# A change to a kernel

A Trainium2 kernel in raw Bass. Each change is traced through the code before it is run; then its result is given, and at the end why.

## The inputs

From the reference program:

~~~python
kernel_name = 'mk_perceiver_d1_seqx_r4_95a5ed'
~~~

The reference program's inputs, by name, type and shape:

~~~text
x: float32 [32, 64, 256]
ctx_1024: float32 [32, 256, 256]
L0_attn_W_in: float32 [256, 4256]
L0_attn_conv_w: float32 [2176, 1, 4]
L0_attn_conv_b: float32 [2176]
L0_attn_A_log: float32 [32]
L0_attn_D_param: float32 [32]
L0_attn_dt_bias: float32 [32]
L0_attn_norm_w: float32 [2048]
L0_attn_W_out: float32 [2048, 256]
L0_ffn_gate_W: float32 [256, 8]
L0_ffn_W1: float32 [8, 256, 128]
L0_ffn_b1: float32 [8, 128]
L0_ffn_W2: float32 [8, 128, 256]
L0_ffn_b2: float32 [8, 256]
L0_ffn_Ws1: float32 [256, 128]
L0_ffn_bs1: float32 [128]
L0_ffn_Ws2: float32 [128, 256]
L0_ffn_bs2: float32 [256]
L0_ffn_route_scale: float32 []
~~~

## The kernel

This version passes the check below. Parts that the changes do not touch are left out, as marked.

~~~python
from contextlib import ExitStack
import concourse.bass as bass
from concourse import mybir
F32 = mybir.dt.float32
F16 = mybir.dt.float16
F32R = mybir.dt.float32r
ALU = mybir.AluOpType
ACT = mybir.ActivationFunctionType
AX_X = mybir.AxisListType.X
P = 128
NB, T, D = 32, 64, 256
S = 256
KC = D // P
NT = NB * T // P
PAIR = P // T
EPS = 1e-5
BLOCKS = 4
BI = S // BLOCKS
CHUNK = 4
SLOTS = T + CHUNK * (BLOCKS - 1)
CHUNKS = SLOTS // CHUNK
TABLE = 80
BIG = 1e30
GT = 4
NG = NT // GT
GB = GT * PAIR
GN = GT * P
HEADS, HD, NS, TAPS = 32, 64, 64, 4
INNER = HEADS * HD
CT = INNER // P
PROJ = 2 * INNER + 2 * NS + HEADS
E, H = 8, 128
ER = 3
REST = PROJ - 2 * INNER
PIECE = 512
IN_PIECES = KC * (2 * INNER // PIECE)
PIECES = IN_PIECES + 1 + E + 1
RAW = 4
LR = 2
PAD = TAPS - 1
RING = 3
CR = 4
N_W = 16
CHAIN_D = 68
def perceiver(nc, x, ctx_rows, W_in, conv_w, conv_b, A_log, D_param, dt_bias, norm_w, W_out,
# ... lines 46 to 49 left out
    dist = nc.dram_tensor("distances", (NB, T, S), F32, kind="Internal").ap()
    w_low = nc.dram_tensor("w_low", (CT, P, 2, KC, P), F32, kind="Internal").ap()
    e_upper = nc.dram_tensor("e_upper", (P, E + 1, 2, D), F32, kind="Internal").ap()
    e_lower = nc.dram_tensor("e_lower", (E + 1, P, 2, D), F32, kind="Internal").ap()
    dist_rows = dist.rearrange("b j i -> (b j) i")
    with ExitStack() as ctx:
        def sb(name, shape, dt=F32):
            return ctx.enter_context(nc.sbuf_tensor(name, shape, dt))
        def sem(name):
            return ctx.enter_context(nc.semaphore(name))
        bank = [ctx.enter_context(nc.psum_tensor(f"bank{i}", [P, 512], F32)) for i in range(8)]
        p_x, p_z, p_t, p_s, p_y0, p_y1, p_o0, p_o1 = bank
        ident = sb("ident", [P, P])
# ... lines 63 to 90 left out
        X = sb("X", [P, NT, D])
# ... lines 92 to 128 left out
        class Chain:
            def __init__(self, engine, sem_):
                self.engine, self.sem, self.base, self.n = engine, sem_, 0, 0
            def link(self, ins, bare=False):
                ins.then_inc(self.sem, 1)
                self.n += 1
                self.engine.wait_ge(self.sem, self.base + self.n)
                if bare:
                    self.engine.memset(spare[:, :], 0.0)
            def enter(self, i, per):
                self.start, self.per = self.base + self.n, per
                self.base, self.n = self.start + i * per, 0
            def leave(self, count):
                assert self.n == self.per, (self.n, self.per)
                self.base, self.n = self.start + count * self.per, 0
        def wait(engine, sem_, value):
            if not isinstance(value, int) or value > 0:
                engine.wait_ge(sem_, value)
        def carrier(pe, psum):
            pe.matmul(psum[:, 0:1], lhsT=ones16[:, :], rhs=ones16[:, 0:1], start=True, stop=True)
        inner = ExitStack()
        with inner:
            def tb(name, shape, dt=F32):
                return inner.enter_context(nc.sbuf_tensor(name, shape, dt))
# ... lines 153 to 168 left out
            R = tb("R", [P, SLOTS + 1, BI + 1])
# ... lines 170 to 183 left out
            def piece_views(i):
                raw_piece, upper, lower = slot[:, i % RAW, :], slot[:, RAW + i % 2, :], slot[:, RAW + 2 + i % 2, :]
                if i < IN_PIECES:
                    c, o = piece_columns(i)
                    return raw_piece, w_in[:, c, o:o + PIECE], lower
                if i == IN_PIECES:
                    raw_piece = raw_piece[:, 0:KC * REST].rearrange("p (c n) -> p c n", c=KC)
                    return raw_piece, w_in[:, :, 2 * INNER:PROJ], w_rest[:, :, :]
                return raw_piece, upper.bitcast(F32R), lower
            def piece_columns(i):
                return i % KC, i // KC * PIECE
            def loads(i):
                return 1 if i <= IN_PIECES else 2
            def stores(i):
                return 1 if i < IN_PIECES else 0 if i == IN_PIECES else 2
            def total(count, i, ring):
                return sum(count(k) for k in range(i % ring, i + 1, ring))
            a_it = NT // CR
            def ahead(engine, fetch, finish):
                def tiles(it, last=False):
                    for k in range(CR):
                        n = it * CR + k
                        if not (last and k == CR - 1):
                            fetch(n + 1, (k + 1) % CR, it + (k + 1) // CR)
                        finish(n, k)
                fetch(0, 0, 0)
                tiles(0)
                with engine.Fori(1, a_it - 1) as it:
                    tiles(it)
                tiles(a_it - 1, last=True)
            def stores_before(n, par):
                return (n - par) * 8
            with nc.Block() as block:
# ... lines 217 to 266 left out
                def _(sp):
                    sp.dma_start(X[:, :, :], x_rows).then_inc(s_x, 16)
                    def load(n, k, before):
                        wait(sp, ctx_in[k], before * 16)
                        wait(sp, a_c_t, (n - CR + 1) * 2)
                        wait(sp, a_mm, n - CR + 1)
                        sp.dma_start(cr[:, k], ctx_tiles[:, bass.ds(n * PAIR, PAIR)]).then_inc(ctx_in[k], 16)
                    def weights():
                        def ld(dst, src):
                            sp.dma_start(dst, src, allow_slow_non_contiguous=True).then_inc(s_w, 16)
                            return 1
# ... lines 278 to 296 left out
                    def store(n, par):
                        wait(sp, a_root, n + 1)
                        sp.dma_start(dist_rows[bass.ds(n * P, P), :], ds[:, par, :]).then_inc(dist_out[par], 16)
                    for k in range(CR):
                        load(k, k, 0)
# ... lines 302 to 325 left out
                def _(v):
# ... lines 327 to 337 left out
                    def normalise(n, par):
                        wait(v, a_x_t, n - 1)
                        wait(v, a_sq, n - 1)
                        v.tensor_scalar(xn[:, par, :], X[:, bass.ds(n, 1), :].rearrange("p o d -> p (o d)"),
                                        mv_a[:, bass.ds(n, 1), 0:1].rearrange("p o d -> p (o d)"),
                                        rs_a[:, bass.ds(n, 1)], ALU.subtract, ALU.mult).then_inc(a_rows_t, 1)
                    def fetch(n, k, inside):
                        par = k % 2
                        for b in range(PAIR):
# ... lines 347 to 350 left out
                            if b == 0:
# ... lines 352 to 354 left out
                                for h in range(2):
                                    ins = v.tensor_tensor_reduce(sqd[:, h, :], cr[:, k, 0, h, :], cr[:, k, 0, h, :], 1.0, 0.0,
                                                                 ALU.mult, ALU.add, aa[:, k, 0, h:h + 1])
                                ins.then_inc(a_aa, 1)
                        if not isinstance(n, int) or n + 1 < NT:
                            normalise(n + 1, 1 - par)
                    def clamp(n, k):
                        par = k % 2
                        v.wait_ge(a_mm, n + 1)
                        v.wait_ge(a_sq, n + 1)
                        wait(v, a_root, n - 1)
                        v.tensor_scalar(dd[:, par, :], bank[4 + par][:, 0:S], bb[:, bass.ds(n, 1)], 0.0,
                                        ALU.add, ALU.max).then_inc(a_clamp, 1)
                    normalise(0, 0)
                    ahead(v, fetch, clamp)
                    v.wait_ge(s_const, 1)
                    def do(ins):
                        ins.then_inc(dve_done, 1)
                        ch.n += 1
                        return ch.n
                    def need(count):
                        v.wait_ge(dve_done, count)
# ... lines 377 to 449 left out
                def _(act):
# ... lines 451 to 453 left out
                    def fetch(n, k, inside):
                        par = k % 2
                        act.wait_ge(a_rows_t, n + 1)
                        wait(act, a_sq, n)
                        act.activation(sq[:, :], xn[:, par, :], ACT.Square, accum_out=bb[:, bass.ds(n, 1)]).then_inc(a_sq, 1)
                        act.wait_ge(a_x_t, n + 1)
                        wait(act, a_mm, n - 1)
# ... lines 461 to 465 left out
                        for h in range(2):
                            ins = act.activation(sqd[:, 2 + h, :], cr[:, k, 1, h, :], ACT.Square, accum_out=aa[:, k, 1, h:h + 1])
                        ins.then_inc(a_aa_act, 1)
                    def root(n, k):
                        par = k % 2
                        act.wait_ge(a_clamp, n + 1)
                        wait(act, dist_out[par], stores_before(n, par))
                        act.activation(ds[:, par, :], dd[:, par, :], ACT.Sqrt).then_inc(a_root, 1)
                    ahead(act, fetch, root)
                    def load_piece(i):
# ... lines 476 to 520 left out
                def _(pe):
                    pe.wait_ge(s_const, 1)
                    def fetch(n, k, inside):
# ... lines 524 to 526 left out
                        for c in range(KC):
                            mm = pe.transpose(bank[par][:, P * c:P * c + P], xn[:, par, P * c:P * c + P], ident[:, :])
                        mm.then_inc(a_x_t, 1)
                        pe.wait_ge(ctx_in[k], inside * 16 + 16)
                        for b in range(PAIR):
                            wait(pe, a_c, n * 2 - 2 + b + 1)
                            for c in range(KC):
                                for h in range(2):
                                    mm = pe.transpose(bank[2 + b][:, S * c + P * h:S * c + P * h + P],
                                                      cr[:, k, b, h, P * c:P * c + P], ident[:, :])
                            mm.then_inc(a_c_t, 1)
                    def products(n, k):
# ... lines 539 to 543 left out
                        for b in range(PAIR):
                            pe.wait_ge(a_c, n * 2 + b + 1)
                            q = slice(T * b, T * b + T)
                            for c in range(KC):
                                pe.matmul(bank[4 + par][q, 0:S], lhsT=xt[:, par, c, q], rhs=ct_t[:, par, b, c, :],
                                          start=(c == 0), stop=False)
                            for h in range(2):
                                mm = pe.matmul(bank[4 + par][q, P * h:P * h + P],
                                               lhsT=aa[:, k, b, h:h + 1].broadcast_to([P, T]), rhs=ident[:, :],
                                               start=False, stop=(h == 1))
                        mm.then_inc(a_mm, 1)
                    ahead(pe, fetch, products)
        def buf(name, shape, dt=F32):
            return sb("d_" + name, shape, dt)
        w_e = sb("w_e", [P, E + 1, 2, D], F32R)
        xg = buf("xg", [P, GT, D])
        U = xg[:, :, :].rearrange("p (h q) d -> p h (q d)", h=2)
        XT = buf("XT", [P, KC, GN], F32R)
# ... lines 562 to 575 left out
        BC = bc_acc
        zth = buf("zth", [P, 2, GN])
        bc_th = zth[0:NS].rearrange("p j (q t) -> p j q t", t=T)
        G = buf("G", [P, GT, T])
        with ExitStack() as experts_phase:
            def shared(name):
                return experts_phase.enter_context(nc.sbuf_tensor("d_" + name, [P, 2, GN], F32R))
            XF = shared("XF")
            XF_low = shared("XF_low")
            hh_up = shared("hh_up")
            hh_low = shared("hh_low")
        acc = buf("acc", [P, 2, GB, T])
        decay = buf("decay", [P, 2, GT, 2, T])
        M = buf("M", [P, 2, GT, 2, T])
        y1 = buf("y1", [P, 2, GN])
        raw = buf("raw", [P, 2, GB, T + PAD])
        bc_raw = raw[0:NS]
        th = buf("th", [P, 2, GN])
        xc = buf("xc", [P, RING, GN])
        zs = buf("zs", [P, RING, GN])
        xd = buf("xd", [P, 2, GT, 2, HD])
        steps = buf("steps", [P, 2, 2 * GT, 2, T], F32R)
        yg = buf("yg", [P, 2, GN])
        ysq = buf("ysq", [P, 2, GN])
        accq = buf("accq", [P, GN])
        e_g = buf("e_g", [P, GT, E])
        sc = buf("sc", [P, GT, E])
        cnt = buf("cnt", [P, GT, E])
        tot = buf("tot", [P, GT])
        gate = buf("gate", [P, GT, E + 1])
        gT = bc_th[0:E + 1, 0].rearrange("p q t -> p (q t)")
        hh = th
        mask = xc[:, 0:2].rearrange("p h (b t) -> p h b t", t=T)
        cmp_, cmp2 = [xd[:, k, 0:GT // 2].rearrange("p q h d -> p (q h d)").rearrange("p (q e f) -> p q e f", e=E, f=E)
                      for k in range(2)]
        names = ("d_const pads spread mask_ready expanded ln_var ln_sd ln_rows ln_t ln_xt_a ln_xt_v dt_logit dt_neg dt_ln "
                 "dt_ready bc_proj bc_in bc_conv bc_tanh bc_ready g_mm g_ready x_proj z_proj x_acc conv_done th_done "
                 "xc_done zth_done zs_done x_t xd_done r_done seg e_done m_done y_mm y_done yg_done sq_done accq_done "
                 "o_mm ssq r_sd logits sig gate_ready gate_t gt_ready h_mm h_done h_up h_low f_mm f_acc d_chain out_done act_link").split()
        sm = {n: sem("d_" + n) for n in names}
        tile_in = [sem(f"tile_in{k}") for k in range(LR)]
        expert_in = [sem(f"expert_in{k}") for k in range(ER)]
        assert (E + 1) % ER == 0 and CT % LR == 0
        AL = "p (q t) -> p q t"
        SHARE = E
        order = [SHARE] + list(range(E))
        PER_F = 2 + GT * E
        x_ch = lambda c: INNER + P * c
        z_ch = lambda c: P * c
        PE_PARTS = (1, 1, 1, 0, 0, 0, 0, 0, 0)
        ACT_PARTS = (0, 1, 1, 0, 1, 0, 1, 0, 0)
        DVE_PARTS = (1, 1, 0, 0, 1, 0, 1, 0, 0)
        def groups(engine, prepare, mamba, experts, chain=None, per=0):
            for _ in prepare(0):
                pass
            mamba(0)
            with engine.Fori(1, NG) as g:
                if chain:
                    chain.enter(g - 1, per)
                parts = prepare(g)
                experts(g - 1, parts)
                for _ in parts:
                    pass
                mamba(g)
                if chain:
                    chain.leave(NG - 1)
            experts(NG - 1, iter(()))
        with nc.Block() as block:
            @block.sync
            def _(sp):
                for k in range(CR):
                    sp.dma_start(cr[:, k], ctx_tiles[:, PAIR * k:PAIR * k + PAIR]).then_inc(ctx_in[k], 16)
                sp.dma_start(w_e[:, :, :, :].bitcast(F32), e_upper).then_inc(s_we, 16)
                def context(g):
                    for k in range(CR):
                        sp.wait_ge(sm["expanded"], (g - 1) * GT + k + 1)
                        sp.dma_start(cr[:, k], ctx_tiles[:, bass.ds((g * GT + k) * PAIR, PAIR)]).then_inc(ctx_in[k], 16)
                def finished(g):
                    sp.wait_ge(sm["f_acc"], (g + 1) * PER_F + 1)
                    sp.dma_start(out_rows[:, bass.ds(g * GT, GT), :], X[:, bass.ds(g * GT, GT), :]).then_inc(sm["out_done"], 16)
                def lower_halves(g, tiles, first=False):
                    for c in tiles:
                        if c >= LR or not first:
                            sp.wait_ge(sm["z_proj"], g * CT + c - LR + 1)
                        sp.dma_start(w_tile[:, c % LR].bitcast(F32), w_low[c]).then_inc(tile_in[c % LR], 16)
                def expert_halves(g, first=False):
                    for n in range(E + 1):
                        if n >= ER or not first:
                            sp.wait_ge(sm["f_mm"], g * (E + 1) + n - ER + 1)
                        sp.dma_start(e_tile[:, n % ER].bitcast(F32), e_lower[order[n]]).then_inc(expert_in[n % ER], 16)
                def feed(g, first=False, last=False):
                    if not last:
                        context(g + 1)
                    lower_halves(g, range(LR, LR + 1))
                    if not first:
                        finished(g - 1)
                    lower_halves(g, range(LR + 1, CT))
                    if not last:
                        lower_halves(g + 1, range(LR))
                    expert_halves(g, first)
# ... lines 676 to 683 left out
            def _(pe):
                pe.wait_ge(s_path, 1)
                pe.wait_ge(sm["d_const"], 1)
                def ln_transpose(g, u):
                    for t in range(GT):
                        pe.wait_ge(sm["ln_rows"], (g * 2 + u) * GT + t + 1)
                        for c in range(KC):
                            mm = pe.transpose(((p_t, p_s), (p_x, p_z))[u][c][:, P * t:P * t + P], xg[:, t, P * c:P * c + P], ident[:, :])
                    mm.then_inc(sm["ln_t"], 1)
                def split_products(psum, weights, tokens):
                    for k in range(KC):
                        w, x = weights(k), tokens(k)
                        pe.matmul(psum, lhsT=w[0], rhs=x[0], start=(k == 0), stop=False)
                        pe.matmul(psum, lhsT=w[0], rhs=x[1], start=False, stop=False)
                        mm = pe.matmul(psum, lhsT=w[1], rhs=x[0], start=False, stop=(k == KC - 1))
                    return mm
                def tokens(k):
                    return XT[:, k, :], XT_low[:, k, :]
                def prepare(g):
                    pe.matmul(p_t[:, :], lhsT=ones16[:, :], rhs=Hd[:, bass.ds(g * GB, GB), 1:T + 1], start=True, stop=True)
                    pe.matmul(p_s[:, :], lhsT=ones16[:, :], rhs=Hd[:, bass.ds(g * GB, GB), 0:T], start=True,
                              stop=True).then_inc(sm["spread"], 1)
                    yield
# ... lines 707 to 735 left out
                    yield
                def keep_warm(n):
                    for _ in range(n):
                        pe.matmul(p_y1[:, :], lhsT=later[:, :], rhs=XT[:, 0, :], start=True, stop=True)
                def output(g, c):
                    pe.wait_ge(sm["yg_done"], g * CT + c + 1)
                    for t in range(GT):
                        mm = pe.matmul((p_o0, p_o1)[t // 2][:, D * (t % 2):D * (t % 2) + D],
                                       lhsT=yg[:, c % 2, P * t:P * t + P], rhs=w_out[:, c, :],
                                       start=(c == 0 and t % 2 == 0), stop=(c == CT - 1), skip_group_check=True)
                    mm.then_inc(sm["o_mm"], 1)
                def mamba(g):
                    def project(c):
                        if c >= 1:
                            pe.wait_ge(sm["x_acc"], g * CT + c)
                        else:
                            wait(pe, sm["h_done"], g * (E + 1))
                        pe.wait_ge(tile_in[c % LR], (g * (CT // LR) + c // LR + 1) * 16)
                        mm = split_products(p_x[:, :], lambda k: (w_in[:, k, x_ch(c):x_ch(c) + P], w_tile[:, c % LR, 1, k, :]), tokens)
                        mm.then_inc(sm["x_proj"], 1)
                        if c >= 1:
                            pe.wait_ge(sm["zs_done"], g * CT + c)
                        mm = split_products(p_z[:, :], lambda k: (w_in[:, k, z_ch(c):z_ch(c) + P], w_tile[:, c % LR, 0, k, :]), tokens)
                        mm.then_inc(sm["z_proj"], 1)
                    def segments(c):
                        pe.wait_ge(sm["r_done"], g * CT + c + 1)
                        if c >= 1:
                            pe.wait_ge(sm["e_done"], g * CT + c)
                        else:
                            pe.wait_ge(sm["g_ready"], g + 1)
                        for half in range(2):
                            mm = pe.matmul(p_s[:, :], lhsT=later[:, :],
                                           rhs=steps[:, c % 2, GT * half:GT * half + GT].rearrange("p q h t -> p (q h t)"),
                                           start=(half == 0), stop=(half == 1))
                        mm.then_inc(sm["seg"], 1)
                    def turn(c):
                        pe.wait_ge(sm["xc_done"], g * CT + c + 1)
                        if c >= 1:
                            pe.wait_ge(sm["xd_done"], g * CT + c)
                        for t in range(GT):
                            mm = pe.transpose(p_t[:, P * t:P * t + P], xc[:, c % RING, P * t:P * t + P], ident[:, :])
                        mm.then_inc(sm["x_t"], 1)
                    def mix(c):
                        pe.wait_ge(sm["xd_done"], g * CT + c + 1)
                        pe.wait_ge(sm["m_done"], g * CT + c + 1)
                        if c >= 1:
                            pe.wait_ge(sm["y_done"], g * CT + c)
                        else:
                            pe.wait_ge(sm["f_acc"], g * PER_F + 1)
                        carrier(pe, p_y0)
                        for t in range(GT):
                            for b in range(PAIR):
                                q = slice(T * b, T * b + T)
                                for h in range(2):
                                    mm = pe.matmul((p_y0, p_y1)[b][HD * h:HD * h + HD, T * t:T * t + T],
                                                   lhsT=xd[q, c % 2, t, h, :], rhs=M[q, c % 2, t, h, :],
                                                   start=True, stop=True)
                        mm.then_inc(sm["y_mm"], 1)
                    def score():
                        for b in range(GB):
                            if b == 0:
                                pe.wait_ge(sm["bc_ready"], g * 2 + 2)
                                pe.wait_ge(sm["dt_ready"], g + 1)
                                carrier(pe, p_s)
                            mm = pe.matmul(p_s[T * (b % 2):T * (b % 2) + T, T * (b // 2):T * (b // 2) + T],
                                           lhsT=BC[:, 0, b, :], rhs=BC[:, 1, b, :], start=True, stop=True)
                        mm.then_inc(sm["g_mm"], 1)
                    for k in range(CT + 2):
                        if k < CT:
                            project(k)
                            if k == 0:
                                score()
                            segments(k)
                        if 1 <= k <= CT:
                            turn(k - 1)
                        if 2 <= k <= CT + 1:
                            mix(k - 2)
                        if 3 <= k <= CT:
                            output(g, k - 3)
                def experts(g, others):
                    next(others, None)
                    output(g, CT - 2)
                    output(g, CT - 1)
                    keep_warm(3)
                    pe.wait_ge(sm["accq_done"], g * CT + CT)
                    for t in range(GT):
                        mm = pe.matmul(p_y0[:, t:t + 1], lhsT=accq[:, P * t:P * t + P], rhs=ones[:, :], start=True, stop=True)
                    mm.then_inc(sm["ssq"], 1)
                    for _ in range(2):
                        next(others, None)
                    keep_warm(9)
                    ln_transpose(g, 1)
                    keep_warm(9)
                    pe.wait_ge(sm["ln_xt_a"], g * 2 + 2)
                    pe.wait_ge(sm["ln_xt_v"], g * 2 + 2)
                    for t in range(GT):
                        mm = split_products(p_y0[:, E * t:E * t + E],
                                            lambda k: (XF[:, k, P * t:P * t + P], XF_low[:, k, P * t:P * t + P]),
                                            lambda k: (w_gate_up[:, k, :], w_gate_low[:, k, :]))
                    mm.then_inc(sm["logits"], 1)
                    def hidden(n):
                        e = order[n]
                        if n >= 2:
                            pe.wait_ge(sm["h_done"], g * (E + 1) + n - 1)
                        pe.wait_ge(expert_in[n % ER], (g * ((E + 1) // ER) + n // ER + 1) * 16)
                        mm = split_products((p_x, p_z)[n % 2][:, :],
                                            lambda k: (w_e[:, e, 0, H * k:H * k + H], e_tile[:, n % ER, 0, H * k:H * k + H]),
                                            lambda k: (XF[:, k, :], XF_low[:, k, :]))
                        mm.then_inc(sm["h_mm"], 1)
                    def down(n):
                        e = order[n]
                        pe.wait_ge(sm["h_low"], g * (E + 1) + n + 1)
                        if n >= 2:
                            pe.wait_ge(sm["f_acc"], g * PER_F + 2 + GT * (n - 2) + 1)
                        if n == 0:
                            pe.wait_ge(sm["gt_ready"], g + 1)
                        for t in range(GT):
                            o = ((p_y0, p_y1), (p_o0, p_o1))[n % 2][t // 2][:, D * (t % 2):D * (t % 2) + D]
                            x = [half[:, n % 2, P * t:P * t + P] for half in (hh_up, hh_low)]
                            w = w_e[:, e, 1, :], e_tile[:, n % ER, 1, :]
                            pe.matmul(o, lhsT=x[0], rhs=w[0], start=True, stop=False)
                            pe.matmul(o, lhsT=x[0], rhs=w[1], start=False, stop=False)
                            mm = pe.matmul(o, lhsT=x[1], rhs=w[0], start=False, stop=(n > 0))
                            if n == 0:
                                mm = pe.matmul(o, lhsT=gT[:, P * t:P * t + P], rhs=b_2[:, :], start=False, stop=True)
                        mm.then_inc(sm["f_mm"], 1)
                    pe.wait_ge(s_we, 16)
                    hidden(0)
                    hidden(1)
                    keep_warm(4)
                    pe.wait_ge(sm["gate_ready"], g + 1)
                    for t in range(GT):
                        mm = pe.transpose(p_y1[0:E + 1, P * t:P * t + P], gate[:, t, :], ident[:, :])
                    mm.then_inc(sm["gate_t"], 1)
                    for n in range(E + 1):
                        down(n)
                        if n + 2 < E + 1:
                            hidden(n + 2)
                        for _ in range(PE_PARTS[n]):
                            next(others, None)
                groups(pe, prepare, mamba, experts)
            @block.scalar
            def _(act):
                act.wait_ge(sm["d_const"], 1)
                def ln_root(g, u):
                    act.wait_ge(sm["ln_var"], g * 2 + u + 1)
                    act.activation(sd[:, u, :], mv[:, u, :, 1], ACT.Sqrt, bias=eps1[:, :]).then_inc(sm["ln_sd"], 1)
                def ln_take(g, u):
                    act.wait_ge(sm["ln_t"], g * 2 + u + 1)
                    act.activation((XT, XF)[u][:, 0, :], (p_t, p_x)[u][:, :], ACT.Copy).then_inc(sm["ln_xt_a"], 1)
                def prepare(g):
                    ln_root(g, 0)
                    yield
                    ln_take(g, 0)
                    yield
                    act.wait_ge(sm["dt_neg"], g + 1)
                    act.activation(dtu[:, :, :], dtn[:, :, :], ACT.Exp).then_inc(sm["act_link"], 1)
                    act.wait_ge(sm["act_link"], g + 1)
                    act.activation(dtl[:, :, :], dtu[:, :, :], ACT.Ln, bias=ones[:, :]).then_inc(sm["dt_ln"], 1)
                    for j in range(2):
                        if j:
                            yield
                        act.wait_ge(sm["bc_proj"], g * 2 + j + 1)
                        pj = (p_s, p_t)[j][0:NS, :].rearrange(AL, t=T)
                        act.activation(bc_raw[:, j, :, PAD:], pj, ACT.Copy)
                        act.activation(bc_acc[:, j], pj, ACT.Identity, bias=cb_bc[:, j:j + 1],
                                       scale=cw_bc[:, j, PAD:TAPS]).then_inc(sm["bc_in"], 1)
                    yield
                    for j in range(2):
                        act.wait_ge(sm["bc_conv"], g * 2 + j + 1)
                        act.activation(bc_th[:, j], bc_acc[:, j], ACT.Tanh).then_inc(sm["bc_tanh"], 1)
                def mamba(g):
                    def take_x(c):
                        act.wait_ge(sm["x_proj"], g * CT + c + 1)
                        if c >= 2:
                            act.wait_ge(sm["conv_done"], g * CT + c - 1)
                        if c >= 2:
                            act.wait_ge(sm["xc_done"], g * CT + c - 1)
                        px = p_x[:, :].rearrange(AL, t=T)
                        act.activation(raw[:, c % 2, :, PAD:], px, ACT.Copy)
                        act.activation(acc[:, c % 2], px, ACT.Identity, bias=cb[:, c:c + 1],
                                       scale=cw[:, c, PAD:TAPS]).then_inc(sm["x_acc"], 1)
                    def tanh_z(c):
                        act.wait_ge(sm["z_proj"], g * CT + c + 1)
                        if c < 2:
                            act.wait_ge(sm["bc_ready"], g * 2 + c + 1)
                        if c >= 2:
                            act.wait_ge(sm["zs_done"], g * CT + c - 1)
                        act.activation(zth[:, c % 2], p_z[:, :], ACT.Tanh, scale=0.5).then_inc(sm["zth_done"], 1)
                    def decays(c):
                        act.wait_ge(sm["seg"], g * CT + c + 1)
                        if c >= 2:
                            act.wait_ge(sm["m_done"], g * CT + c - 1)
                        act.activation(decay[:, c % 2].rearrange("p q h t -> p (q h t)"), p_s[:, :],
                                       ACT.Exp).then_inc(sm["e_done"], 1)
                    def tanh_x(c):
                        act.wait_ge(sm["conv_done"], g * CT + c + 1)
                        if c >= 2:
                            act.wait_ge(sm["xc_done"], g * CT + c - 1)
                        act.activation(th[:, c % 2].rearrange(AL, t=T), acc[:, c % 2], ACT.Tanh).then_inc(sm["th_done"], 1)
                    def square(c):
                        act.wait_ge(sm["yg_done"], g * CT + c + 1)
                        if c >= 2:
                            act.wait_ge(sm["accq_done"], g * CT + c - 1)
                        act.activation(ysq[:, c % 2], yg[:, c % 2], ACT.Square).then_inc(sm["sq_done"], 1)
# ... lines 941 to 948 left out
                def experts(g, others):
# ... lines 950 to 957 left out
                    for n in range(E + 1):
# ... lines 959 to 961 left out
                        act.activation(hh[:, n % 2], (p_x, p_z)[n % 2][:, :], ACT.Gelu,
                                       bias=b_1[:, order[n]:order[n] + 1]).then_inc(sm["h_done"], 1)
                        act.wait_ge(sm["h_done"], g * (E + 1) + n + 1)
                        if n >= 2:
# ... lines 966 to 971 left out
            def _(pool):
                pool.memset(bc_raw[:, :, :, 0:PAD], 0.0).then_inc(sm["pads"], 1)
                pool.wait_ge(sm["pads"], 1)
                pool.memset(raw[:, :, :, 0:PAD], 0.0)
                pool.memset(gate[:, :, E:E + 1], 1.0).then_inc(sm["d_const"], 1)
                with pool.Fori(0, NG) as g:
                    pool.wait_ge(sm["dt_ready"], g + 1)
                    def make_steps(c):
                        if c >= 2:
                            pool.wait_ge(sm["seg"], g * CT + c - 1)
                        pool.tensor_tensor(steps[:, c % 2],
                                           da_s[:, :, 2 * c:2 * c + 2].rearrange("p q (h o) -> p q h o", o=1).broadcast_to([P, 2 * GT, 2, T]),
                                           tri[:, :].rearrange("p (a b t) -> p a b t", a=1, b=1).broadcast_to([P, 2 * GT, 2, T]),
                                           ALU.mult).then_inc(sm["r_done"], 1)
                    def make_mix(c):
                        pool.wait_ge(sm["e_done"], g * CT + c + 1)
                        if c == 0:
                            pool.wait_ge(sm["g_ready"], g + 1)
                        if c >= 2:
                            pool.wait_ge(sm["y_mm"], g * CT + c - 1)
                        pool.tensor_tensor(M[:, c % 2], decay[:, c % 2],
                                           G[:, :, :].rearrange("p q (o t) -> p q o t", o=1).broadcast_to([P, GT, 2, T]),
                                           ALU.mult).then_inc(sm["m_done"], 1)
                    def gate_y(c):
                        pool.wait_ge(sm["y_done"], g * CT + c + 1)
                        if c >= 2:
                            pool.wait_ge(sm["o_mm"], g * CT + c - 1)
                            pool.wait_ge(sm["sq_done"], g * CT + c - 1)
                        pool.tensor_tensor(yg[:, c % 2], y1[:, c % 2], zs[:, c % RING], ALU.mult).then_inc(sm["yg_done"], 1)
                    def sum_squares(c):
                        pool.wait_ge(sm["sq_done"], g * CT + c + 1)
                        if c == 0:
                            pool.tensor_tensor(accq[:, :], ysq[:, 0], zero[:, :].broadcast_to([P, GN]), ALU.add).then_inc(sm["accq_done"], 1)
                        else:
                            pool.wait_ge(sm["accq_done"], g * CT + c)
                            pool.tensor_tensor(accq[:, :], accq[:, :], ysq[:, c % 2], ALU.add).then_inc(sm["accq_done"], 1)
                    make_steps(0)
                    for k in range(CT + 3):
# ... lines 1010 to 1024 left out
            def _(v):
                ch = Chain(v, sm["d_chain"])
                v.memset(spare[:, :], 0.0).then_inc(sm["f_acc"], 1)
                v.wait_ge(sm["f_acc"], 1)
                v.wait_ge(sm["d_const"], 1)
                def xtile(g, t):
                    return X[:, bass.ds(g * GT + t, 1), :].rearrange("p o d -> p (o d)")
                def ln_stats(g, u):
                    for t in range(GT):
                        ins = v.bn_stats(bn[:, u, t, :], xtile(g, t))
                    ch.link(ins, bare=True)
                    for t in range(GT):
                        ins = v.bn_aggr(mv[:, u, t, :], bn[:, u, t, :])
                    ins.then_inc(sm["ln_var"], 1)
                def ln_rows(g, u):
                    v.wait_ge(sm["ln_sd"], g * 2 + u + 1)
                    ch.link(v.reciprocal(rs[:, u, :], sd[:, u, :]))
                    for t in range(GT):
                        v.tensor_scalar(xg[:, t, :], xtile(g, t), mv[:, u, t, 0:1], rs[:, u, t:t + 1], ALU.subtract,
                                        ALU.mult).then_inc(sm["ln_rows"], 1)
                def ln_take(g, u):
                    v.wait_ge(sm["ln_t"], g * 2 + u + 1)
                    up, low_ = ((XT, XT_low), (XF, XF_low))[u]
                    psum = ((p_t, p_s), (p_x, p_z))[u]
                    ch.link(v.tensor_copy(up[:, 1, :], psum[1][:, :]))
                    v.tensor_tensor(low_[:, 1, :], psum[1][:, :], up[:, 1, :].bitcast(F32), ALU.subtract)
                    v.wait_ge(sm["ln_xt_a"], g * 2 + u + 1)
                    v.tensor_tensor(low_[:, 0, :], psum[0][:, :], up[:, 0, :].bitcast(F32), ALU.subtract).then_inc(sm["ln_xt_v"], 1)
                def prepare(g):
# ... lines 1054 to 1057 left out
                    for h in range(2):
                        ins = v.scalar_tensor_tensor(mask[:, h].rearrange("p b t -> p (b t)"), p_s[:, :], row_id[:, h:h + 1],
                                                     U[:, h, :], ALU.is_le, ALU.mult)
                    ins.then_inc(sm["mask_ready"], 1)
                    yield
                    for t in range(GT):
                        v.wait_ge(sm["expanded"], g * GT + t // 2 * 2 + 2)
                        ins = v.tensor_tensor(xtile(g, t), xtile(g, t), (p_t, p_s)[t // 2][:, D * (t % 2):D * (t % 2) + D], ALU.add)
                    ch.link(ins, bare=True)
                    ln_stats(g, 0)
                    yield
# ... lines 1069 to 1073 left out
                    ch.link(v.tensor_tensor(dtv[:, :, :], p_t[:, 0:GT * HEADS].rearrange("p (q h) -> p q h", h=HEADS),
                                            dtb[:, :].rearrange("p (o h) -> p o h", o=1).broadcast_to([P, GT, HEADS]), ALU.add))
                    v.scalar_tensor_tensor(dtn[:, :, :], dtv[:, :, :], -1.0, dtv[:, :, :], ALU.mult,
                                           ALU.min).then_inc(sm["dt_neg"], 1)
                    yield
                    v.wait_ge(sm["dt_ln"], g + 1)
                    ch.link(v.tensor_scalar(dtd[:, :, :], dtu[:, :, :], 1.0, -1.0, ALU.add, ALU.add))
                    ch.link(v.tensor_scalar(dte[:, :, :], dtd[:, :, :], 0.0, None, ALU.is_equal))
                    ch.link(v.tensor_tensor(dtd[:, :, :], dtd[:, :, :], dte[:, :, :], ALU.add))
                    ch.link(v.tensor_tensor(dtl[:, :, :], dtl[:, :, :], dte[:, :, :], ALU.add))
                    ch.link(v.reciprocal(dtd[:, :, :], dtd[:, :, :]))
                    ch.link(v.tensor_tensor(dtl[:, :, :], dtl[:, :, :], dtu[:, :, :], ALU.mult))
                    ch.link(v.tensor_tensor(dtl[:, :, :], dtl[:, :, :], dtd[:, :, :], ALU.mult))
                    ch.link(v.scalar_tensor_tensor(dt_[:, :, :], dtv[:, :, :], 0.0, dtl[:, :, :], ALU.max, ALU.add))
                    ch.link(v.scalar_tensor_tensor(da[:, :, :], dt_[:, :, :], -1.0,
                                                   a_exp[:, :].rearrange("p (o h) -> p o h", o=1).broadcast_to([P, GT, HEADS]),
# ... lines 1090 to 1094 left out
                    for j in range(2):
                        v.wait_ge(sm["bc_in"], g * 2 + j + 1)
                        for k in range(PAD - 1, -1, -1):
                            ins = v.scalar_tensor_tensor(bc_acc[:, j], bc_raw[:, j, :, k:k + T], cw_bc[:, j, k:k + 1],
                                                         bc_acc[:, j], ALU.mult, ALU.add)
                            if k:
                                ch.link(ins)
                        ins.then_inc(sm["bc_conv"], 1)
                    yield
                    for j in range(2):
                        v.wait_ge(sm["bc_tanh"], g * 2 + j + 1)
                        v.scalar_tensor_tensor(BC[:, j], bc_th[:, j], 1.0, bc_acc[:, j], ALU.add,
                                               ALU.mult).then_inc(sm["bc_ready"], 1)
                    yield
# ... lines 1109 to 1112 left out
                def mamba(g):
                    def conv(c):
                        v.wait_ge(sm["x_acc"], g * CT + c + 1)
                        for k in range(PAD - 1, -1, -1):
                            a = acc[:, c % 2]
                            ins = v.scalar_tensor_tensor(a, raw[:, c % 2, :, k:k + T], cw[:, c, k:k + 1], a, ALU.mult, ALU.add)
                            if k:
                                ch.link(ins)
                        ins.then_inc(sm["conv_done"], 1)
                    def silu_z(c):
                        v.wait_ge(sm["zth_done"], g * CT + c + 1)
                        if c >= RING:
                            v.wait_ge(sm["yg_done"], g * CT + c - RING + 1)
                        v.scalar_tensor_tensor(zs[:, c % RING], zth[:, c % 2], 1.0, p_z[:, :], ALU.add,
                                               ALU.mult).then_inc(sm["zs_done"], 1)
                    def silu_x(c):
                        v.wait_ge(sm["th_done"], g * CT + c + 1)
                        if c >= RING:
                            v.wait_ge(sm["x_t"], g * CT + c - RING + 1)
                        v.scalar_tensor_tensor(xc[:, c % RING].rearrange(AL, t=T), th[:, c % 2].rearrange(AL, t=T), 1.0,
                                               acc[:, c % 2], ALU.add, ALU.mult).then_inc(sm["xc_done"], 1)
                    def scale_x(c):
                        v.wait_ge(sm["x_t"], g * CT + c + 1)
                        if c >= 2:
                            v.wait_ge(sm["y_mm"], g * CT + c - 1)
                        v.tensor_tensor(xd[:, c % 2], p_t[:, :].rearrange("p (q h d) -> p q h d", q=GT, h=2),
                                        dt_[:, :, 2 * c:2 * c + 2].rearrange("p q (h o) -> p q h o", o=1).broadcast_to([P, GT, 2, HD]),
                                        ALU.mult).then_inc(sm["xd_done"], 1)
                    def skip_x(c):
                        v.wait_ge(sm["y_mm"], g * CT + c + 1)
                        if c >= 2:
                            v.wait_ge(sm["yg_done"], g * CT + c - 1)
                        for b in range(PAIR):
                            xv = xc[:, c % RING].rearrange("p (q b t) -> p q b t", q=GT, b=PAIR)[:, :, b, :]
                            yv = y1[:, c % 2].rearrange("p (q b t) -> p q b t", q=GT, b=PAIR)[:, :, b, :]
                            ins = v.scalar_tensor_tensor(yv, xv, d_ch[:, c:c + 1],
                                                         (p_y0, p_y1)[b][:, 0:GT * T].rearrange("p (q t) -> p q t", t=T),
                                                         ALU.mult, ALU.add)
                        ins.then_inc(sm["y_done"], 1)
                    for k in range(CT + 3):
                        if k < CT:
                            conv(k)
                            silu_z(k)
                        if 1 <= k <= CT:
                            scale_x(k - 1)
                        if k < CT:
                            silu_x(k)
                        if 2 <= k <= CT + 1:
                            skip_x(k - 2)
                def experts(g, others):
                    next(others, None)
                    v.wait_ge(sm["r_sd"], g + 1)
                    ch.link(v.reciprocal(rs[:, 2, :], sd[:, 2, :]))
                    v.wait_ge(sm["o_mm"], g * CT + CT)
                    for t in range(GT):
                        ins = v.scalar_tensor_tensor(xtile(g, t), (p_o0, p_o1)[t // 2][:, D * (t % 2):D * (t % 2) + D],
                                                     rs[:, 2, t:t + 1], xtile(g, t), ALU.mult, ALU.add)
                    ch.link(ins, bare=True)
                    ln_stats(g, 1)
                    ln_rows(g, 1)
                    ln_take(g, 1)
                    next(others, None)
                    v.wait_ge(sm["sig"], g + 1)
                    ch.link(v.tensor_scalar(e_g[:, :, :], e_g[:, :, :], 1.0, None, ALU.add))
                    ch.link(v.reciprocal(e_g[:, :, :], e_g[:, :, :]))
                    ch.link(v.tensor_scalar(sc[:, :, :], e_g[:, :, :], rsc[:, 0:1], None, ALU.mult))
                    mine = sc[:, :, :].rearrange("p q (e o) -> p q e o", o=1).broadcast_to([P, GT, E, E])
                    other = sc[:, :, :].rearrange("p q (o f) -> p q o f", o=1).broadcast_to([P, GT, E, E])
                    v.tensor_tensor(cmp_[:, :, :, :], other, mine, ALU.is_equal).then_inc(sm["d_chain"], 1)
                    ch.n += 1
                    ch.link(v.tensor_tensor(cmp2[:, :, :, :], other, mine, ALU.is_gt))
                    ch.link(v.tensor_tensor(cmp_[:, :, :, :], cmp_[:, :, :, :],
                                            below[:, :, :].rearrange("p (o e) f -> p o e f", o=1).broadcast_to([P, GT, E, E]), ALU.mult))
                    ch.link(v.tensor_tensor(cmp_[:, :, :, :], cmp_[:, :, :, :], cmp2[:, :, :, :], ALU.add))
                    ch.link(v.tensor_reduce(cnt[:, :, :], cmp_[:, :, :, :], AX_X, ALU.add))
                    ch.link(v.scalar_tensor_tensor(e_g[:, :, :], cnt[:, :, :], 2.0, sc[:, :, :], ALU.is_lt, ALU.mult))
                    ch.link(v.tensor_reduce(tot[:, :], e_g[:, :, :], AX_X, ALU.add))
                    ch.link(v.reciprocal(tot[:, :], tot[:, :]))
                    v.tensor_tensor(gate[:, :, 0:E], e_g[:, :, :],
                                    tot[:, :].rearrange("p (q o) -> p q o", o=1).broadcast_to([P, GT, E]),
                                    ALU.mult).then_inc(sm["gate_ready"], 1)
                    next(others, None)
                    v.wait_ge(sm["gate_t"], g + 1)
                    v.tensor_copy(gT[:, :], p_y1[0:E + 1, :]).then_inc(sm["gt_ready"], 1)
                    for n in range(E + 1):
                        v.wait_ge(sm["f_mm"], g * (E + 1) + n + 1)
                        banks = ((p_y0, p_y1), (p_o0, p_o1))[n % 2]
                        if n == 0:
                            for h in range(2):
                                xx = X[:, bass.ds(g * GT + 2 * h, 2), :]
                                v.tensor_tensor(xx, xx, banks[h][:, :].rearrange("p (q d) -> p q d", q=2),
                                                ALU.add).then_inc(sm["f_acc"], 1)
                            v.wait_ge(sm["f_acc"], g * PER_F + 2 + 1)
                        for t in range(GT if n else 0):
                            if n >= 2:
                                v.wait_ge(sm["f_acc"], g * PER_F + 2 + GT * (n - 2) + t + 1 + 1)
                            v.scalar_tensor_tensor(xtile(g, t), banks[t // 2][:, D * (t % 2):D * (t % 2) + D],
                                                   gate[:, t, order[n]:order[n] + 1], xtile(g, t), ALU.mult,
                                                   ALU.add).then_inc(sm["f_acc"], 1)
                        for _ in range(DVE_PARTS[n]):
                            next(others, None)
                groups(v, prepare, mamba, experts, ch, CHAIN_D)
_INS = ["x", "ctx_1024", "L0_attn_W_in", "L0_attn_conv_w", "L0_attn_conv_b", "L0_attn_A_log", "L0_attn_D_param",
        "L0_attn_dt_bias", "L0_attn_norm_w", "L0_attn_W_out", "L0_ffn_gate_W", "L0_ffn_W1", "L0_ffn_b1", "L0_ffn_W2",
        "L0_ffn_b2", "L0_ffn_Ws1", "L0_ffn_bs1", "L0_ffn_Ws2", "L0_ffn_bs2", "L0_ffn_route_scale"]
def kernel(**inputs):
    import numpy as _np
    import concourse.bacc as _bacc
    from concourse import mybir as _mybir
    from concourse.bass_utils import run_bass_kernel_spmd as _run
    nc = _bacc.Bacc("TRN2", target_bir_lowering=False, num_devices=1)
    arrays, args = {}, []
    for name in _INS:
        a = _np.ascontiguousarray(inputs[name])
        if name == "L0_ffn_route_scale":
            a = a.reshape(1)
        arrays[f"in_{name}_dram"] = a
        args.append(nc.dram_tensor(f"in_{name}_dram", a.shape, _mybir.dt.from_np(a.dtype), kind="ExternalInput").ap())
    args.append(nc.dram_tensor("out_dram", (NB, T, D), F32, kind="ExternalOutput").ap())
    perceiver(nc, *args)
    r = _run(nc, [arrays], core_ids=[0])
    return r.results[0]["out_dram"]
~~~

## The check

Each version is built for the chip and then run in the instruction-level simulator with its race detector on. The run must end, and the outputs must be finite and agree with the reference within bounds. A version can fail by a data race, a semaphore race, a deadlock, NaN or inf, wrong values, a read of memory that it has not written, or a refusal by the build. The simulator fills memory that was never written with NaN and refuses most reads of bytes that still belong to an earlier tile.

## Change 1, to the kernel above

~~~diff
--- before.py
+++ after.py
@@ -618,8 +618,8 @@
         assert (E + 1) % ER == 0 and CT % LR == 0
         AL = "p (q t) -> p q t"
         SHARE = E
-        order = [SHARE] + list(range(E))
-        PER_F = 2 + GT * E
+        order = [0, SHARE] + list(range(1, E))
+        PER_F = GT * (E + 1)
         x_ch = lambda c: INNER + P * c
         z_ch = lambda c: P * c
         PE_PARTS = (1, 1, 1, 0, 0, 0, 0, 0, 0)
@@ -846,8 +846,8 @@
                         e = order[n]
                         pe.wait_ge(sm["h_low"], g * (E + 1) + n + 1)
                         if n >= 2:
-                            pe.wait_ge(sm["f_acc"], g * PER_F + 2 + GT * (n - 2) + 1)
-                        if n == 0:
+                            pe.wait_ge(sm["f_acc"], g * PER_F + GT * (n - 1) + 1)
+                        if order[n] == SHARE:
                             pe.wait_ge(sm["gt_ready"], g + 1)
                         for t in range(GT):
                             o = ((p_y0, p_y1), (p_o0, p_o1))[n % 2][t // 2][:, D * (t % 2):D * (t % 2) + D]
@@ -855,22 +855,23 @@
                             w = w_e[:, e, 1, :], e_tile[:, n % ER, 1, :]
                             pe.matmul(o, lhsT=x[0], rhs=w[0], start=True, stop=False)
                             pe.matmul(o, lhsT=x[0], rhs=w[1], start=False, stop=False)
-                            mm = pe.matmul(o, lhsT=x[1], rhs=w[0], start=False, stop=(n > 0))
-                            if n == 0:
+                            mm = pe.matmul(o, lhsT=x[1], rhs=w[0], start=False, stop=(order[n] != SHARE))
+                            if order[n] == SHARE:
                                 mm = pe.matmul(o, lhsT=gT[:, P * t:P * t + P], rhs=b_2[:, :], start=False, stop=True)
                         mm.then_inc(sm["f_mm"], 1)
                     pe.wait_ge(s_we, 16)
                     hidden(0)
                     hidden(1)
-                    keep_warm(4)
-                    pe.wait_ge(sm["gate_ready"], g + 1)
-                    for t in range(GT):
-                        mm = pe.transpose(p_y1[0:E + 1, P * t:P * t + P], gate[:, t, :], ident[:, :])
-                    mm.then_inc(sm["gate_t"], 1)
+                    keep_warm(0)
                     for n in range(E + 1):
                         down(n)
                         if n + 2 < E + 1:
                             hidden(n + 2)
+                        if order[n + 1:n + 2] == [SHARE]:
+                            pe.wait_ge(sm["gate_ready"], g + 1)
+                            for t in range(GT):
+                                mm = pe.transpose(p_o1[0:E + 1, P * t:P * t + P], gate[:, t, :], ident[:, :])
+                            mm.then_inc(sm["gate_t"], 1)
                         for _ in range(PE_PARTS[n]):
                             next(others, None)
                 groups(pe, prepare, mamba, experts)
@@ -1192,23 +1193,22 @@
                                     tot[:, :].rearrange("p (q o) -> p q o", o=1).broadcast_to([P, GT, E]),
                                     ALU.mult).then_inc(sm["gate_ready"], 1)
                     next(others, None)
-                    v.wait_ge(sm["gate_t"], g + 1)
-                    v.tensor_copy(gT[:, :], p_y1[0:E + 1, :]).then_inc(sm["gt_ready"], 1)
                     for n in range(E + 1):
+                        if order[n] == SHARE:
+                            v.wait_ge(sm["gate_t"], g + 1)
+                            v.tensor_copy(gT[:, :], p_o1[0:E + 1, :]).then_inc(sm["gt_ready"], 1)
                         v.wait_ge(sm["f_mm"], g * (E + 1) + n + 1)
                         banks = ((p_y0, p_y1), (p_o0, p_o1))[n % 2]
-                        if n == 0:
-                            for h in range(2):
-                                xx = X[:, bass.ds(g * GT + 2 * h, 2), :]
-                                v.tensor_tensor(xx, xx, banks[h][:, :].rearrange("p (q d) -> p q d", q=2),
-                                                ALU.add).then_inc(sm["f_acc"], 1)
-                            v.wait_ge(sm["f_acc"], g * PER_F + 2 + 1)
-                        for t in range(GT if n else 0):
-                            if n >= 2:
-                                v.wait_ge(sm["f_acc"], g * PER_F + 2 + GT * (n - 2) + t + 1 + 1)
-                            v.scalar_tensor_tensor(xtile(g, t), banks[t // 2][:, D * (t % 2):D * (t % 2) + D],
-                                                   gate[:, t, order[n]:order[n] + 1], xtile(g, t), ALU.mult,
-                                                   ALU.add).then_inc(sm["f_acc"], 1)
+                        for t in range(GT):
+                            if n:
+                                v.wait_ge(sm["f_acc"], g * PER_F + GT * (n - 1) + t + 1 + 1)
+                            part = banks[t // 2][:, D * (t % 2):D * (t % 2) + D]
+                            if order[n] == SHARE:
+                                ins = v.tensor_tensor(xtile(g, t), xtile(g, t), part, ALU.add)
+                            else:
+                                ins = v.scalar_tensor_tensor(xtile(g, t), part, gate[:, t, order[n]:order[n] + 1],
+                                                             xtile(g, t), ALU.mult, ALU.add)
+                            ins.then_inc(sm["f_acc"], 1)
                         for _ in range(DVE_PARTS[n]):
                             next(others, None)
                 groups(v, prepare, mamba, experts, ch, CHAIN_D)
~~~

### Trace

1. Hunks in order.
   - `order` becomes `[0, SHARE, 1..7]`, and `PER_F` goes from 34 to 36.
   - PE `down`: new `f_acc` threshold for n >= 2. The `gt_ready` wait and the `b_2` matmul move from n == 0 to the SHARE slot, n == 1.
   - PE `experts`: `keep_warm(4)` becomes `keep_warm(0)`. The `gate_ready` wait and gate transposes move after `down(0)` and `hidden(2)`, into `p_o1` instead of `p_y1`.
   - DVE `experts`: the `gate_t` wait and the `gT` copy move into the loop at n == 1. Every slot now does four per-tile accumulations on `X`, with `f_acc` waits for n >= 1. Slot 0 reads `gate[:, t, 0:1]`; slot 1 is a plain add.

2. `f_acc` counts. The memset of `spare` gives 1. Group g then adds 9*4 = 36 = `PER_F`.
   - DVE n=1, t=0 waits for 36g+2, which is reached by n=0, t=0. For n=8, t=3 it waits for 36g+33, reached by n=7, t=3 (1+28+4 = 33).
   - PE `down(2)` waits for 36g+5, which means all four slot 0 reads of `p_y0/p_y1` are done. `down(8)` waits for 36g+29, all of slot 6.
   - `finished` waits for 36(g+1)+1, and `mix(0)` of group g for 36g+1. Both match the group end.

3. Expert order. `expert_halves` loads `e_lower[order[n]]`, `hidden` and `down` use `order[n]`, and the Gelu bias uses `order[n]`. All follow the new list. `b_2` is multiplied by `gT`, whose row E is 1.0 from the pool memset, and it is added once, in the SHARE slot. The stop flag falls on the last matmul of each group. Values agree.

4. Does the transpose into `p_o1` overwrite live data? Its earlier content is the mamba output, read by DVE's `scalar_tensor_tensor(xtile(g, t), (p_o0, p_o1)...)` before `ln_take(g, 1)`. PE has passed `pe.wait_ge(sm["ln_xt_v"], g * 2 + 2)` by then, so those reads are over. `down(0)` uses `p_y0/p_y1` only, and `hidden(2)` uses `p_x`. The next PE write to `p_o1` is `down(1)`, behind `gt_ready` from the DVE copy. Four transposes of [128, 9] fill 512 fp32 columns, one bank. That closes the bank.

5. Is `p_y0` still protected? It holds the logits, and `down(0)` formerly waited for `gt_ready`, hence for `sig`. Now it waits for `h_low`, which follows the first Gelu. The instruction reading the logits is in the left-out ACT lines 950 to 957. If it precedes the Gelu loop on ACT's strict FIFO, `h_done` covers it. The printed DVE code never reads the logits from PSUM. The printed lines show no fault here.

6. `gT` lives in `zth[0:9, 0]`, and its last reader moves to `down(1)`. The next writer is ACT's Tanh into `bc_th`, the fifth ACT part. `ACT_PARTS = (0, 1, 1, 0, 1, 0, 1, 0, 0)` puts it at n=6 when one part is taken before the loop, or n=4 with two. Those slots use `hidden(6)` or `hidden(4)`, issued after `down(1)` on PE. The exact part count is left out, but the placement leaves room.

7. Is there a new cycle? PE `down(1)` needs the DVE copy, which comes after DVE slot 0 and its part. DVE slot 0 needs `f_mm` from `down(0)`, which no longer needs the gate. PE's n=0 part runs before `down(1)`. ACT's n=2 wait on `h_mm` can be met, since `hidden(2)` is issued before the `gate_ready` wait. A cycle would close if the DVE n=0 part depended on something PE issues from `down(1)` on, its n=1 part included. Lines 707 to 735 and 1069 to 1073 are left out, and nothing printed shows that dependence.

8. Which waits left with the removed block? The old DVE sequence was: write `gate` (inc `gate_ready`), wait `gate_t`, copy `gT`, wait `f_mm`, and so on. PE incremented `gate_t` only after waiting for `gate_ready`. That wait therefore proved to DVE that its own `gate` write had completed before it read `gate[:, t, order[n]:order[n] + 1]`. Now slot 0 reads `gate[:, t, 0:1]` before any `gate_t` wait.

9. What else orders that write with the read in a middle group? `next(others, None)` runs DVE's third part. It probably holds `ln_rows`, whose linked reciprocal comes after the gate write. A wait for that later instruction would cover it. Those lines are partly left out, so no more is claimed.

10. The last group, g = NG-1 = 3, is called as `experts(NG - 1, iter(()))`. `next(others, None)` issues nothing. The DVE stream is then:
    - `v.tensor_tensor(gate[:, :, 0:E], ...).then_inc(sm["gate_ready"], 1)`
    - `v.wait_ge(sm["f_mm"], 28)`
    - `v.scalar_tensor_tensor(xtile(g, 0), part, gate[:, 0, 0:1], ...)`.

    There is no `ch.link`, no wait on `gate_ready`, and `if n:` skips the `f_acc` wait.

11. Does `f_mm` >= 28 imply the gate write? `down(0)` waits for `h_low`, with `hidden(0)` waiting for `expert_in` and `s_we` before it. PE's `gate_ready` wait now stands after `down(0)`. The printed waits of Gelu and `hidden` concern `h_done`, `h_mm` and `f_mm`. Only an unprinted wait on the gate in the chain that leads to `h_low` could close it, and that chain needs no gate value. The expert path is fed by `XF`, ready before the gate computation ends.

12. Is same-engine order enough on VectorE? The Trainium skill's Vector engine page states that the drain does not make a same-engine read-after-write safe. A `[P,1]` operand read by the next op as a per-partition scalar was measured stale without a semaphore. This is that form exactly: `gate` is written, then the next datapath instruction takes it as a pointer scalar. The kernel otherwise waits in such pairs: `ch.link(v.reciprocal(rs...))`, the `act_link` wait, and the per-tile `f_acc` waits.

13. Remaining pairs. Slot 1 is behind `gate_t`, so the later slots' gate reads are ordered. Slot 0's `X` reads follow a linked residual add. The `gT` copy has equal partition starts, one PSUM input and an SBUF output, which is legal. Build limits are untouched.

14. Weighing. The one fault the printed lines carry is the unordered write and read of `gate` on DVE in the last group, created by moving `gate_t` past slot 0. It holds on every schedule as a missing ordering. A deadlock through left-out parts is a smaller possibility. The forecast is that the race detector reports a data race on `gate`.

Verdict before the run: it fails with a data race (chance of passing: 22 in 100).

### Result

The version failed with a data race.

~~~text
RaceCondition: Single-core race (core 0)
READ(d_gate) without proper synchronization with prior op WRITE(d_gate) which is DVE instruction #1620, but this READ is only synchronized with DVE instructions through #1619.
Prior Instruction I-7554 : DVE TensorTensor wait:S[d_d_chain]>=272 out=[dt.float32@d_gate_set:[[36, 128], [9, 4], [1, 8]]] in=[dt.float32@d_e_g_set:[[32, 128], [1, 32]], dt.float32@d_tot_set:[[4, 128], [1, 4], [0, 8]]] op=AluOpType.mult  update:S[d_gate_ready]++1
Current Instruction I-7556 : DVE TensorScalarPtr wait:S[d_f_mm]>=28 out=[dt.float32@X_set+3072:[[4096, 128], [1, 256]]] in=[dt.float32@bank4_set:[[512, 128], [1, 256]], dt.float32@d_gate_set:[[36, 128], [1, 1]], dt.float32@X_set+3072:[[4096, 128], [1, 256]]] op0=AluOpType.mult reverse0=False op1=AluOpType.add reverse1=False apply_transpose=False is_tensor_scalar_addr=False is_scalar_tensor_tensor=True is_tensor_tensor_scan=False negate_second_output=False  update:S[d_f_acc]++1
~~~

## Trying a fix

Steps 8, 10 and 12 found it: I-7554 is the `gate` write, DVE #1620, and I-7556 the slot 0 read, ordered only through #1619; `f_mm` >= 28 is 9*3+1. DVE needs its own `gate_ready` wait there; a `ch.link` would change the `CHAIN_D` count.

~~~diff
--- before.py
+++ after.py
@@ -1194,4 +1194,5 @@
                                     ALU.mult).then_inc(sm["gate_ready"], 1)
                     next(others, None)
+                    v.wait_ge(sm["gate_ready"], g + 1)
                     for n in range(E + 1):
                         if order[n] == SHARE:
~~~

`gate_ready` rises once per group with the `gate` write, so g + 1 proves that write finished before slot 0 reads it, in every group. The increment is already issued ahead of the wait on the same engine, so no cycle appears, and `CHAIN_D` keeps its count. The remaining risk is a fault that this race hid in the last group, in left-out ACT lines or around `gT`; the counts of `f_acc` agree, so passing is likely. Chance of passing: 88 in 100.

The patched version passed the check.

The pass confirms that DVE's own wait on `gate_ready` orders the slot 0 read, and the counts and left-out parts hold in the simulator; the patched version was not run on a chip. The wait cures the fault. It orders only a write and reads that depend on it, gives up no part of the change, and keeps PE's `down(0)` ahead of PE's wait for the gate. The printed lines show no second place to mend.

## Why change 1 failed

Before the change, slot 0 was SHARE and did not read `gate`. PE raised `gate_t` only after its own `gate_ready` wait, so DVE's `gate_t` wait before the loop proved the write complete. The rule is the one of the Trainium skill's Vector engine page that step 12 names. A chip can be harmed unless the `f_mm` wait happens to last long enough; this kernel was not run there.

The trace in hindsight. The forecast was right. Steps 8, 10 and 12 decided it, and they hold. Step 12's phrase "the next datapath instruction takes it" fits tile 0, whose read is the one reported; the reads of tiles 1 to 3 come after it. Steps 5, 6, 7, 9 and 11 rested on left-out lines. The pass of the patched version settles the doubts of 5, 6 and 7 for the simulator, since the patch touches none of them; the message settles 11. One sentence of step 11 is false: the printed waits of `hidden` are on `h_done` and `expert_in`, and the only printed wait in ACT's Gelu loop is on `h_done`; no printed wait there is on `h_mm` or `f_mm`. The conclusion of step 11 does not rest on that list. The message names the last group, and no race was reported in the middle groups that ran before it. That suits the guess of step 9, but the lines that would show the ordering are left out.

To carry over. When work is reordered or a wait is moved, check that each VectorE read of bytes that VectorE wrote, a per-partition scalar included, still comes after a wait or an explicit drain that implies the write is complete. The wait may be on the write itself, on a later VectorE compute instruction, or on another engine that waited for the write. Check it also in the last group, where the interleaved parts are empty.
